# A change to a kernel

A Trainium2 kernel in raw Bass. Each change is traced through the code before it is run; then its result is given, and at the end why.

## The inputs

From the reference program:

~~~python
kernel_name = 'mk_adaln_d1_jaxref_r4_1d2b17'
_drawn_inputs = setup_inputs
def setup_inputs(seed: int=0):
    np.random.seed(seed)
    _w = jnp.asarray
    def _L0_attn_setup():
        import jax, jax.numpy as jnp
        import numpy as np
        HIDDEN = 1024
        HEAD_DIM = 128
        N_Q_HEADS = 32
        N_KV_HEADS = 8
        SLIDING_WINDOW = 256
        ROPE_THETA = 10000.0
        BATCH, SEQ = (1, 512)
        def _rope(t, pos):
            d = t.shape[-1]
            half = d // 2
            inv_freq = ROPE_THETA ** (-jnp.arange(half, dtype=jnp.float32) / half)
            ang = pos[:, None].astype(jnp.float32) * inv_freq[None, :]
            cos = jnp.cos(ang)[None, :, None, :]
            sin = jnp.sin(ang)[None, :, None, :]
            t1, t2 = (t[..., :half], t[..., half:])
            return jnp.concatenate([t1 * cos - t2 * sin, t1 * sin + t2 * cos], axis=-1)
        key = jax.random.key(seed)
        ks = jax.random.split(key, 5)
        w_scale = HIDDEN ** (-0.5)
        return {'x': jax.random.normal(ks[0], (BATCH, SEQ, HIDDEN), jnp.float32), 'wq': jax.random.normal(ks[1], (HIDDEN, N_Q_HEADS * HEAD_DIM), jnp.float32) * w_scale, 'wk': jax.random.normal(ks[2], (HIDDEN, N_KV_HEADS * HEAD_DIM), jnp.float32) * w_scale, 'wv': jax.random.normal(ks[3], (HIDDEN, N_KV_HEADS * HEAD_DIM), jnp.float32) * w_scale, 'wo': jax.random.normal(ks[4], (N_Q_HEADS * HEAD_DIM, HIDDEN), jnp.float32) * w_scale}
    _L0_attn_in = _L0_attn_setup()
    def _L0_ffn_setup():
        import jax, jax.numpy as jnp
        import numpy as np
        N_EXPERTS = 8
        TOP_K = 2
        D_MODEL = 1024
        RANK = 64
        key = jax.random.key(seed)
        k0, k1, k2, k3 = jax.random.split(key, 4)
        inputs = jax.random.normal(k0, (4, 512, D_MODEL), dtype=jnp.float32)
        gate_w = jax.random.normal(k1, (N_EXPERTS, D_MODEL), dtype=jnp.float32) * 0.02
        lora_A = jax.random.normal(k2, (N_EXPERTS, RANK, D_MODEL), dtype=jnp.float32) * 0.02
        lora_B = jax.random.normal(k3, (N_EXPERTS, D_MODEL, RANK), dtype=jnp.float32) * 0.02
        return {'inputs': inputs, 'gate_w': gate_w, 'lora_A': lora_A, 'lora_B': lora_B}
    _L0_ffn_in = _L0_ffn_setup()
    _L0_c = _w((lambda *s: np.random.randn(*s).astype(np.float32) * 0.05)(4, 1024))
    _L0_wmod = _w((lambda *s: np.random.randn(*s).astype(np.float32) * 0.05)(1024, 6 * 1024) * 1024 ** (-0.5))
    _d = {'L0_attn_x': _L0_attn_in['x'], 'L0_attn_wq': _L0_attn_in['wq'], 'L0_attn_wk': _L0_attn_in['wk'], 'L0_attn_wv': _L0_attn_in['wv'], 'L0_attn_wo': _L0_attn_in['wo'], 'L0_ffn_gate_w': _L0_ffn_in['gate_w'], 'L0_ffn_lora_A': _L0_ffn_in['lora_A'], 'L0_ffn_lora_B': _L0_ffn_in['lora_B'], 'L0_c': _L0_c, 'L0_wmod': _L0_wmod}
    _x0 = _d['L0_attn_x']
    _d['L0_attn_x'] = jax.random.normal(jax.random.fold_in(jax.random.key(seed), 1), (4, 512, 1024), dtype=_x0.dtype)
    del _x0
    return _d
def setup_inputs(seed=0):
    import zlib
    import numpy as np
    out = dict(_drawn_inputs(seed))
    spreads = {}
    factors = {'L0_ffn_gate_w': 3.524, 'L0_ffn_lora_A': 3.049, 'L0_ffn_lora_B': 3.055}
    for name, (base, spread) in spreads.items():
        noise = np.random.default_rng([zlib.crc32(name.encode()), seed]).standard_normal(out[name].shape)
        drawn = base * np.exp(spread * noise) if base else spread * noise
        out[name] = jnp.asarray(drawn.astype(out[name].dtype))
    for name, factor in factors.items():
        out[name] = (out[name] * factor).astype(out[name].dtype)
    return out
~~~

## The kernel

This version passes the check below. Parts that the changes do not touch are left out, as marked.

~~~python
from contextlib import ExitStack
import numpy as np
import concourse.bass as bass
from concourse import mybir
F32 = mybir.dt.float32
F32R = mybir.dt.float32r
U32 = mybir.dt.uint32
ALU = mybir.AluOpType
ACT = mybir.ActivationFunctionType
P = 128
BATCH, SEQ, D = 4, 512, 1024
HEADS, KV = 32, 8
GQ = HEADS // KV
HD = 128
WINDOW = 256
KT = D // P
QT = SEQ // P
UNITS = QT * GQ
SCALE = HD ** -0.5
EPS = 1e-5
E, R = 8, 64
ET = E * R // P
TILES = BATCH * QT
FAR = 3.0e38
NEG = -3.0e38
# ... lines 26 to 32 stand in the diff
    half = HD // 2
    inv = (np.float32(10000.0) ** (-np.arange(half, dtype=np.float32) / np.float32(half))).astype(np.float32)
    ang = inv[:, None] * np.arange(SEQ, dtype=np.float32)[None, :]
    cos, sin = np.cos(ang).astype(np.float32), np.sin(ang).astype(np.float32)
    p, j = np.arange(P)[:, None], np.arange(P)[None, :]
    mask = np.zeros((P, 3 * P), np.float32)
    mask[:, :P][~(j > p)] = NEG
    mask[:, 2 * P:][~(j <= p)] = NEG
# ... lines 41 to 47 left out
def adaln_block(nc, x, wq, wk, wv, wo, gate_w, lora_a, lora_b, c, wmod, cos, sin, mask, ident, iota, out):
    x_rows = x.rearrange("b s d -> (b s) d")
    out_rows = out.rearrange("b s d -> (b s) d")
    mod_d = nc.dram_tensor("mod_scratch", (6 * BATCH, D), F32, kind="Internal").ap()
    x1_d = nc.dram_tensor("x1_scratch", (BATCH * SEQ, D), F32, kind="Internal").ap()
    with ExitStack() as top:
        def sb(stack, name, shape, dt=F32):
            return stack.enter_context(nc.sbuf_tensor(name, shape, dt))
        def sem(name):
            return top.enter_context(nc.semaphore(name))
        bank = [top.enter_context(nc.psum_tensor(f"bank{i}", [P, 512], F32)) for i in range(8)]
        ident_t = sb(top, "ident_t", [P, P])
        modT = [sb(top, f"modT{l}", [P, BATCH, 2, KT]) for l in range(2)]
        modcur = sb(top, "modcur", [P, 1, 2, KT])
        barrier = sem("barrier")
        def plain(ins):
            return ins.wait_op(barrier, 5, "sem-ge")
# ... lines 65 to 68 left out
        wm = [sb(p0, f"wm{i}", [P, KT, 512]) for i in range(2)]
        c_rows = sb(p0, "c_rows", [BATCH, D])
        c_sig = sb(p0, "c_sig", [BATCH, D])
        cT = sb(p0, "cT", [P, KT, BATCH])
        mrow = [sb(p0, f"mrow{i}", [BATCH, 512]) for i in range(2)]
        mabs = sb(p0, "mabs", [BATCH, 512])
        msgn = sb(p0, "msgn", [BATCH, 512])
        p0.close()
        NM = 6 * D // 512
        s_wm = [sem(f"s_wm{i}") for i in range(2)]
        s_c0 = sem("s_c0"); s_id = sem("s_id")
        s_sig = sem("s_sig"); s_v0 = sem("s_v0"); s_ct = sem("s_ct"); s_ctc = sem("s_ctc")
        s_mm0 = sem("s_mm0"); s_mr = sem("s_mr"); s_mt = sem("s_mt"); s_mc = sem("s_mc"); s_md = [sem("s_md0"), sem("s_md1")]
        def is_gate(j):
            return (j // 2) % 3 == 2
        def p0_sp(eng):
            eng.dma_start(ident_t[:], ident).then_inc(s_id, 16)
# ... lines 86 to 90 left out
        def p0_act(eng):
            eng.wait_ge(s_c0, 16)
            eng.activation(c_sig[:], c_rows[:], ACT.Exp, scale=-1.0).then_inc(s_sig, 1)
            gates = 0
            for j in range(NM):
                eng.wait_ge(s_mm0, j + 1)
                if not is_gate(j):
# ... lines 98 to 101 left out
                    eng.activation(mrow[j % 2][:], bank[j % 2][0:BATCH, :], ACT.Copy).then_inc(s_mr, 1)
                else:
                    eng.wait_ge(s_v0, v0_done[j])
                    q = j // 2 * BATCH
                    eng.dma_start(mod_d[q:q + BATCH, (j % 2) * 512:(j % 2 + 1) * 512], mrow[j % 2][:]).then_inc(s_md[j % 2], 16)
# ... lines 107 to 112 left out
        def p0_dve(eng):
# ... lines 114 to 118 left out
            eng.tensor_tensor(c_rows[:], c_rows[:], c_sig[:], ALU.mult).then_inc(s_v0, 1)
            eng.wait_ge(s_ct, 1)
            eng.tensor_copy(cT[:], bank[2][:, 0:KT * BATCH].rearrange("p (k b) -> p k b", b=BATCH)).then_inc(s_ctc, 1)
            turned = 0
            for j in range(NM):
                part, half = divmod(j, 2)
                if is_gate(j):
# ... lines 126 to 129 left out
                    acc = bank[j % 2][0:BATCH, :]
                    steps = [
                        lambda: eng.tensor_scalar(mabs[:], acc, -1.0, None, ALU.mult),
                        lambda: eng.tensor_tensor(mabs[:], mabs[:], acc, ALU.max),
                        lambda: eng.tensor_scalar(mabs[:], mabs[:], 0.25, None, ALU.max),
                        lambda: eng.tensor_scalar(msgn[:], acc, 0.0, 2.0, ALU.is_ge, ALU.mult),
                        lambda: eng.tensor_scalar(msgn[:], msgn[:], -1.0, None, ALU.add),
                        lambda: eng.tensor_tensor(mrow[j % 2][:], msgn[:], mabs[:], ALU.mult),
# ... lines 138 to 141 left out
                else:
                    turned += 1
                    eng.wait_ge(s_mt, turned)
                    src = bank[2 + turned % 2][:, 0:4 * BATCH].rearrange("p (k b) -> p b k", b=BATCH)
# ... lines 146 to 148 left out
        def p0_pe(eng):
            eng.wait_ge(s_id, 16)
            eng.wait_ge(s_v0, 3)
            for k in range(KT):
                m = eng.transpose(bank[2][:, k * BATCH:(k + 1) * BATCH], c_rows[:, k * P:(k + 1) * P], ident_t[0:BATCH, 0:BATCH])
# ... lines 154 to 156 left out
            def turn(j):
# ... lines 158 to 165 left out
                for k in range(4):
                    m = eng.transpose(bank[2 + turned % 2][:, k * BATCH:(k + 1) * BATCH], mrow[j % 2][:, k * P:(k + 1) * P],
                                      ident_t[0:BATCH, 0:BATCH])
                m.then_inc(s_mt, 1)
            for j in range(NM):
# ... lines 171 to 176 left out
                for k in range(KT):
                    m = eng.matmul(bank[j % 2][0:BATCH, :], cT[:, k, :], wm[j % 2][:, k, :], start=k == 0, stop=k == KT - 1)
# ... lines 179 to 183 left out
        def sl(pair, f):
            return tuple(f(t) for t in pair)
        def split_pair(stack, name, shape):
            return sb(stack, name + "_hi", shape, F32R), sb(stack, name + "_lo", shape, F32R)
        hT = split_pair(p1, "hT", [P, KT, SEQ])
        acc = sb(p1, "acc", [P, QT, D])
        w_q = split_pair(p1, "w_q", [P, KT, GQ * HD])
        w_k = split_pair(p1, "w_k", [P, KT, HD])
        w_v = split_pair(p1, "w_v", [P, KT, HD])
        w_o = split_pair(p1, "w_o", [P, GQ, D])
        stage = [sb(p1, f"stage{i}", [P, 1024]) for i in range(2)]
        qo = split_pair(p1, "qo", [P, GQ, SEQ])
        kt_ = split_pair(p1, "kt_", [P, SEQ])
        v_ = split_pair(p1, "v_", [P, QT, HD])
        swapped = [sb(p1, f"swapped{i}", [P, SEQ]) for i in range(2)]
        rotated = [sb(p1, f"rotated{i}", [P, SEQ]) for i in range(2)]
        prob = sb(p1, "prob", [P, GQ, 3 * P])
        cos_t = sb(p1, "cos_t", [P, SEQ])
        sin_t = sb(p1, "sin_t", [P, SEQ])
        mask_t = sb(p1, "mask_t", [P, 3 * P])
        nbias = sb(p1, "nbias", [P, UNITS])
        rowsum = sb(p1, "rowsum", [P, UNITS])
        rrow = sb(p1, "rrow", [P, UNITS])
        stats = sb(p1, "stats", [P, QT, 2, 6])
        mv = sb(p1, "mv", [P, QT, 2])
        lnv = sb(p1, "lnv", [P, 6, QT])
        with ExitStack() as a:
            pT = [split_pair(a, f"pT{i}", [P, 3, GQ * P]) for i in range(2)]
        with ExitStack() as a:
            xb = sb(a, "xb", [P, QT, D])
            ga_t = sb(a, "ga_t", [P, D])
        p1.close()
        s_cst = sem("s_cst")
        s_stage = [sem("s_stage0"), sem("s_stage1")]
        s_split = sem("s_split")
        s_proj = sem("s_proj")
        s_wo = sem("s_wo")
        s_act = sem("s_act")
        s_dve = sem("s_dve")
# ... lines 223 to 229 stand in the diff
        s_ln = sem("s_ln"); s_sq = sem("s_sq"); s_xn = sem("s_xn"); s_lnT = sem("s_lnT"); s_lna = sem("s_lna"); s_lnh = sem("s_lnh"); s_h = sem("s_h")
        s_fin = sem("s_fin"); s_acc0 = sem("s_acc0"); s_mc1 = sem("s_mc1")
# ... lines 232 to 238 stand in the diff
            if j == 0 or j == 5:
                w = wv if j == 0 else wk
                return w[:, bass.ds(g * HD, HD)].rearrange("(k p) n -> p k n", p=P), "p (k n) -> p k n", dict(n=HD)
            if j <= 4:
                k = 2 * (j - 1)
                return wq[k * P:(k + 2) * P, bass.ds(g * GQ * HD, GQ * HD)].rearrange("(k p) n -> p k n", p=P), "p (k n) -> p k n", dict(k=2)
            return wo[bass.ds(g * GQ * HD + (j - 6) * HD, HD), :], None, None
        def load_chunk(eng, slot, j, g):
# ... lines 247 to 251 left out
        def p1_sp(eng):
            for t, src in ((cos_t, cos), (sin_t, sin), (mask_t, mask)):
# ... lines 254 to 259 left out
        s_hi = sem("s_hi")
        def chunk(j):
            slot = (1 + j) % 2
            if j == 0:
                dst = sl(w_v, lambda w: w[:])
            elif j <= 4:
                dst = sl(w_q, lambda w: w[:, 2 * (j - 1):2 * j, :])
            elif j == 5:
                dst = sl(w_k, lambda w: w[:])
            else:
                dst = sl(w_o, lambda w: w[:, j - 6, :])
# ... lines 271 to 274 left out
        def act_chunk(eng, n, j):
# ... lines 276 to 278 left out
            elif j == 5:
                eng.wait_ge(s_proj, 6 * n + 2)
            elif j == 6:
                eng.wait_ge(s_wo, 8 * n + 1)
            eng.wait_ge(s_stage[slot], 16 * (5 * n + (1 + j) // 2 + 1))
            eng.activation(dst[0], src, ACT.Copy).then_inc(s_hi, 1)
# ... lines 285 to 288 left out
        def first_chunk(eng, pool):
# ... lines 290 to 293 left out
            else:
                eng.wait_ge(s_stage[slot], 16)
                eng.activation(dst[0], src, ACT.Copy).then_inc(s_hi, 1)
        def p1_pool(eng):
            eng.sem_inc(s_split, 1)
# ... lines 299 to 302 left out
        def mm3(eng, o, st, mv_, start, stop):
            eng.matmul(o, st[0], mv_[0], start=start, stop=False)
            eng.matmul(o, st[0], mv_[1], start=False, stop=False)
            return eng.matmul(o, st[1], mv_[0], start=False, stop=stop)
        def pe_project(eng, n, name, w, cols, bk, waits):
            bank_free(eng, n, name)
            for k in range(KT):
                if k in waits:
                    eng.wait_ge(*waits[k])
                m = mm3(eng, bank[bk][:], sl(w, lambda t: t[:, k, cols]), sl(hT, lambda t: t[:, k, :]), k == 0, k == KT - 1)
            m.then_inc(s_proj, 1)
        def pe_wo(eng, n, half, first_of_bank):
            t, c = divmod(half, 2)
            if half == 0:
                eng.wait_ge(s_ol, QT * n + QT)
            if half >= 2:
                eng.wait_ge(s_wor, 8 * n + half)
            elif first_of_bank is not None:
                first_of_bank(half)
            for h in range(GQ):
# ... lines 323 to 340 stand in the diff
                m = eng.transpose(bank[5 + u % 2][:, b * P:(b + 1) * P], prob[:, u % GQ, b * P:(b + 1) * P], ident_t[:])
            m.then_inc(s_T, 1)
        def pe_values(eng, n, i):
# ... lines 344 to 354 stand in the diff
                if u + LA < UNITS:
# ... lines 356 to 369 stand in the diff
                pe_project(eng, n, "K", w_k, slice(0, HD), 0, waits)
                return
            eng.wait_ge(s_wor, 8 * n + 1)
            eng.wait_ge(*waits[0])
            for k in range(KT):
                eng.wait_ge(s_h, KT * b + k + 1)
                m = mm3(eng, bank[0][:], sl(w_k, lambda t: t[:, k, :]), sl(hT, lambda t: t[:, k, :]), k == 0, k == KT - 1)
            m.then_inc(s_proj, 1)
        def pe_qv(eng, n):
            for h in range(GQ):
                waits = {2 * q: (s_split, 10 * n + 4 + q) for q in range(4)} if h == 0 else {}
                pe_project(eng, n, f"Q{h}", w_q, slice(h * HD, (h + 1) * HD), 1 - h % 2, waits)
            for u in range(LA):
                pe_scores(eng, n, u)
            pe_project(eng, n, "V", w_v, slice(0, HD), 1, {})
        def pe_ln_turn(eng, b1, m_):
            for k in range(KT):
                if k == 0:
                    eng.wait_ge(s_xn, QT * b1 + QT)
                if k >= 2:
                    eng.wait_ge(s_lna, KT * b1 + k - 1)
                for t in range(QT):
                    m = eng.transpose(bank[2 + k % 2][:, t * P:(t + 1) * P], xb[:, t, k * P:(k + 1) * P], ident_t[:])
                m.then_inc(s_lnT, 1)
        def p1_pe(eng):
            eng.sem_inc(s_proj, 1)
            eng.sem_inc(s_wo, 1)
            pe_ln_turn(eng, 0, None)
            with eng.Fori(0, BATCH) as b:
# ... lines 399 to 401 left out
                with eng.Fori(1, KV) as g:
                    n = b * KV + g
                    pe_k(eng, n)
                    for half in range(8):
                        pe_wo(eng, n - 1, half, lambda hf: bank_free(eng, n, f"wo{hf}"))
                    eng.wait_ge(s_wor, 8 * n + 1)
                    pe_qv(eng, n)
                    pe_attention(eng, n)
                n = b * KV + (KV - 1)
                eng.wait_ge(s_split, 10 * n + 12)
                for half in range(6):
                    pe_wo(eng, n, half, None)
# ... lines 414 to 419 stand in the diff
            if r >= 2:
                eng.wait_ge(s_qk, 5 * n + r - 1)
            half = HD // 2
            bk = bank[0 if r % 2 == 0 else 1]
            eng.activation(swapped[slot][0:half, :], bk[half:HD, :], ACT.Copy)
            eng.activation(swapped[slot][half:HD, :], bk[0:half, :], ACT.Copy).then_inc(s_act, 1)
            if r:
                act_chunk(eng, n, 5 + r)
            dst = kt_[0][:] if r == 0 else qo[0][:, r - 1, :]
            eng.wait_ge(s_ra, 5 * n + r + 1)
            eng.activation(dst, rotated[slot][:], ACT.Copy).then_inc(s_rh, 1)
        def act_project(eng, n):
            for j in (0, 1):
                act_chunk(eng, n, j)
            act_rope(eng, n, 0)
            for j in (2, 3, 4, 5):
                act_chunk(eng, n, j)
# ... lines 437 to 450 stand in the diff
                    eng.wait_ge(s_T, UNITS * n + u + 1)
                    if h == 0 and i >= 2:
                        eng.wait_ge(s_pv, QT * n + i - 1)
                    if u == 0 and first is not None:
                        eng.wait_ge(s_x1, 16 * QT * first + 16)
                    nk = len(key_tiles(i))
                    eng.activation(pT[i % 2][0][:, 0:nk, h * P:(h + 1) * P],
                                   bank[5 + u % 2][:, 0:nk * P].rearrange("p (b q) -> p b q", q=P), ACT.Copy).then_inc(s_pth, 1)
                if s < UNITS:
                    w = P * len(key_tiles(s // GQ))
                    tile = prob[:, s % GQ, 0:w]
# ... lines 462 to 473 stand in the diff
        def act_ln(eng, b1):
            eng.wait_ge(s_ln, LN_STEPS * b1 + LN_VAR)
            eng.activation(lnv[:, 1, :], lnv[:, 0, :], ACT.Sqrt).then_inc(s_sq, 1)
            for k in range(KT):
                eng.wait_ge(s_lnT, KT * b1 + k + 1)
                if k == 0:
                    eng.wait_ge(s_mc1, b1 + 1)
                if k >= 2:
                    eng.wait_ge(s_h, KT * b1 + k - 1)
                eng.activation(rotated[k % 2][:], bank[2 + k % 2][:], ACT.Identity, bias=modcur[:, 0, 0, k:k + 1],
                               scale=modcur[:, 0, 1, k:k + 1]).then_inc(s_lna, 1)
                eng.wait_ge(s_lna, KT * b1 + k + 1)
                eng.activation(hT[0][:, k, :], rotated[k % 2][:], ACT.Copy).then_inc(s_lnh, 1)
        def p1_act(eng):
            eng.sem_inc(s_x1, 16)
            act_load_x(eng, 0, range(QT))
            first_chunk(eng, False)
            act_ln(eng, 0)
            with eng.Fori(0, BATCH) as b:
                act_project(eng, KV * b)
                act_attention(eng, KV * b, b)
                with eng.Fori(1, KV) as g:
                    n = b * KV + g
                    act_project(eng, n)
                    act_attention(eng, n, None)
                n = b * KV + (KV - 1)
                act_load_x(eng, (b + 1) % BATCH, range(QT))
                eng.dma_start(ga_t[:], mod_d[bass.ds(2 * BATCH + b, 1), :].partition_broadcast(P) if False else
                              mod_d[bass.ds(2 * BATCH + b, 1), :].broadcast_to([P, D])).then_inc(s_ga, 16)
                act_ln(eng, b + 1)
                act_load_x(eng, b, range(QT))
                for t in range(QT):
                    eng.wait_ge(s_fin, 2 * QT * b + 2 * t + 2)
                    eng.dma_start(x1_d[bass.ds(b * SEQ + t * P, P), :], xb[:, t, :]).then_inc(s_x1, 16)
            eng.wait_ge(s_x1, 16 * TILES + 16)
        LN_VAR = 3 * QT + 1
        def dve_rope(eng, n, r):
            slot = r % 2
            bk = bank[0 if r % 2 == 0 else 1]
            eng.wait_ge(s_proj, 6 * n + 2 + r)
            eng.tensor_tensor(rotated[slot][:], bk[:], cos_t[:], ALU.mult).then_inc(s_dve, 1)
            eng.wait_ge(s_act, 7 * n + r + 1)
            eng.tensor_tensor(swapped[slot][:], swapped[slot][:], sin_t[:], ALU.mult).then_inc(s_rs, 1)
            eng.wait_ge(s_rs, 5 * n + r + 1)
            eng.wait_ge(s_dve, 5 * n + r + 1)
            eng.tensor_tensor(rotated[slot][:], rotated[slot][:], swapped[slot][:], ALU.add).then_inc(s_ra, 1)
            eng.wait_ge(s_rh, 5 * n + r + 1)
            eng.wait_ge(s_ra, 5 * n + r + 1)
            hi, lo = (kt_[0][:], kt_[1][:]) if r == 0 else (qo[0][:, r - 1, :], qo[1][:, r - 1, :])
            eng.tensor_tensor(lo, rotated[slot][:], hi.bitcast(F32), ALU.subtract).then_inc(s_qk, 1)
        def dve_wo(eng, n, half):
            t, cc = divmod(half, 2)
            eng.wait_ge(s_wo, 8 * n + half + 2)
            a = acc[:, t, cc * 512:(cc + 1) * 512]
# ... lines 528 to 548 stand in the diff
                    i, h = divmod(u, GQ)
                    nk = len(key_tiles(i))
                    eng.wait_ge(s_pth, UNITS * n + u + 1)
                    hi, lo = (p[:, 0:nk, h * P:(h + 1) * P] for p in pT[i % 2])
                    eng.tensor_tensor(lo, bank[5 + u % 2][:, 0:nk * P].rearrange("p (b q) -> p b q", q=P), hi.bitcast(F32),
                                      ALU.subtract).then_inc(s_ptl, 1)
# ... lines 555 to 566 stand in the diff
                cnt[0] += 1
                ins.then_inc(semaphore, 1)
            def after():
                eng.wait_ge(semaphore, base + cnt[0])
            for t in range(ntile):
                wait_x(t)
                do(plain(eng.bn_stats(st[:, t, 0, :], xt(t)[:, 0:512])))
                do(eng.bn_stats(st[:, t, 1, :], xt(t)[:, 512:1024]))
                after()
                do(plain(eng.bn_aggr(mv_[:, t, :], st[:, t, :, :].rearrange("p a s -> p (a s)"))))
# ... lines 577 to 581 left out
            do(eng.tensor_tensor(lv[:, 2, :], lv[:, 1, :], lv[:, 1, :], ALU.mult)); after()
            do(eng.tensor_tensor(lv[:, 2, :], lv[:, 2, :], lv[:, 0, :], ALU.mult)); after()
            do(eng.tensor_scalar(lv[:, 2, :], lv[:, 2, :], -0.5, 1.5, ALU.mult, ALU.add)); after()
            do(eng.tensor_tensor(lv[:, 3, :], lv[:, 2, :], lv[:, 1, :], ALU.mult)); after()
            do(eng.tensor_scalar(lv[:, 4, :], mv_[:, :, 0], -1.0, None, ALU.mult)); after()
            do(eng.tensor_tensor(lv[:, 5, :], lv[:, 4, :], lv[:, 3, :], ALU.mult)); after()
            assert cnt[0] == steps, cnt
        def dve_ln(eng, b1, b, xloads, fill, fill2):
            eng.tensor_copy(modcur[:, 0, :, :], modT[0][:, bass.ds(b, 1), :, :].rearrange("p o s k -> p (o s) k")).then_inc(s_mc1, 1)
            ln_ops(eng, lambda t: xb[:, t, :], stats, mv, lnv, LN_STEPS, LN_STEPS * b1, s_ln, QT,
                   lambda t: eng.wait_ge(s_xb[t], 16 * xloads), lambda: eng.wait_ge(s_sq, b1 + 1), fill)
            for t in range(QT):
                eng.tensor_scalar(xb[:, t, :], xb[:, t, :], lnv[:, 3, t:t + 1], lnv[:, 5, t:t + 1], ALU.mult, ALU.add).then_inc(s_xn, 1)
            fill2()
            for k in range(KT):
                eng.wait_ge(s_lnh, KT * b1 + k + 1)
                eng.tensor_tensor(hT[1][:, k, :], rotated[k % 2][:], hT[0][:, k, :].bitcast(F32), ALU.subtract).then_inc(s_h, 1)
        def p1_dve(eng):
            eng.sem_inc(s_v, 1)
            eng.sem_inc(s_wor, 1)
# ... lines 602 to 604 left out
            with eng.Fori(0, BATCH) as b:
                for r in range(1 + GQ):
                    dve_rope(eng, KV * b, r)
                dve_attention(eng, KV * b)
                with eng.Fori(1, KV) as g:
# ... lines 610 to 614 left out
                    for r in range(1, 1 + GQ):
# ... lines 616 to 621 left out
                dve_ln(eng, b + 1, (b + 1) % BATCH, 2 * b + 2, lambda t: dve_wo(eng, n, t), fill2)
                dve_wo(eng, n, 6)
                dve_wo(eng, n, 7)
                eng.wait_ge(s_ga, 16 * b + 16)
                eng.wait_ge(s_wor, 8 * n + 9)
                for t in range(QT):
                    eng.tensor_tensor(acc[:, t, :], acc[:, t, :], ga_t[:], ALU.mult).then_inc(s_fin, 1)
                    eng.wait_ge(s_fin, 2 * QT * b + 2 * t + 1)
                    eng.wait_ge(s_xb[t], 16 * (2 * b + 3))
                    eng.tensor_tensor(xb[:, t, :], xb[:, t, :], acc[:, t, :], ALU.add).then_inc(s_fin, 1)
                eng.wait_ge(s_fin, 2 * QT * b + 2 * QT)
# ... lines 633 to 635 left out
        def tile_slot(buf, t):
            return buf[:, bass.ds(t % SLOTS, 1), :].rearrange("p o d -> p (o d)")
        aT = split_pair(p2, "aT", [P, KT, E * R])
        bT = split_pair(p2, "bT", [P, ET, D])
        gT = split_pair(p2, "gT", [P, KT, E])
        h2 = [split_pair(p2, f"h2{i}", [P, KT, P]) for i in range(2)]
        hf = sb(p2, "hf", [P, KT, P])
        x1 = sb(p2, "x1", [P, SLOTS, D])
        xn2 = sb(p2, "xn2", [P, D])
        gb = sb(p2, "gb", [P, SLOTS, D])
        us = sb(p2, "us", [P, E, R])
        usT = split_pair(p2, "usT", [P, ET, P])
        yo = sb(p2, "yo", [P, D])
        mod2 = [sb(p2, f"mod2{i}", [P, 2, KT]) for i in range(2)]
# ... lines 650 to 661 left out
        a_in = sb(p2, "a_in", [P, ET, D])
        b_in = sb(p2, "b_in", [P, KT, E, R])
        g_in = sb(p2, "g_in", [E, D])
        p2.close()
        t_in = sem("t_in"); t_T = sem("t_T"); t_hi = sem("t_hi"); t_lo = sem("t_lo")
        t_x1 = [sem("t_x10"), sem("t_x11")]; t_gb = [sem("t_gb0"), sem("t_gb1")]
        t_ln = sem("t_ln"); t_sq = sem("t_sq"); t_xn = sem("t_xn"); t_hT = sem("t_hT"); t_aff = sem("t_aff")
        t_h2h = sem("t_h2h"); t_h2 = sem("t_h2"); t_mc = sem("t_mc")
        t_lg = sem("t_lg"); t_GT = sem("t_GT"); t_hfree = sem("t_hfree"); t_ya = sem("t_ya")
        t_U = sem("t_U"); t_G = sem("t_G"); t_gate = sem("t_gate"); t_e = sem("t_e"); t_us = sem("t_us"); t_UT = sem("t_UT")
        t_uh = sem("t_uh"); t_ul = sem("t_ul"); t_Y = sem("t_Y"); t_y = sem("t_y"); t_out = sem("t_out")
        NTURN = KT + 2 * ET + 1
        LN2_STEPS = 3 + 8
        GATE = 9
        def turned_weights():
            for k in range(KT):
                yield [a_in[:, cc, k * P:(k + 1) * P] for cc in range(ET)], sl(aT, lambda a: a[:, k, :]), P
            for cc in range(ET):
                for half in range(2):
                    yield [b_in[:, 4 * half + j, 2 * cc:2 * cc + 2, :].rearrange("p e r -> p (e r)") for j in range(4)], \
                        sl(bT, lambda w: w[:, cc, half * 512:(half + 1) * 512]), P
            yield [g_in[:, k * P:(k + 1) * P] for k in range(KT)], sl(gT, lambda g: g[:].rearrange("p k e -> p (k e)")), E
        def p2_sp(eng):
            eng.dma_start(a_in[:], lora_a.rearrange("(c e) r d -> (e r) c d", e=2)).then_inc(t_in, 16)
            for e in range(E):
# ... lines 687 to 692 stand in the diff
            eng.dma_start(tile_slot(gb, t), mod_d[bass.ds(5 * BATCH + t % TILES // QT, 1), :].broadcast_to([P, D])).then_inc(t_gb[slot], 16)
        def tile_pairs(eng, body):
            with eng.Fori(0, TILES // 2 - 1) as q:
                for z in range(2):
                    body(2 * q + 1 + z, (1 + z) % 2, q + (1 if z == 0 else 2))
        def p2_act_ln(eng, t, slot):
            eng.wait_ge(t_ln, LN2_STEPS * t + 4)
            eng.activation(lnv2[:, 1, :], lnv2[:, 0, :], ACT.Sqrt).then_inc(t_sq, 1)
        def p2_act_h(eng, t, slot):
            for half in range(2):
# ... lines 703 to 706 left out
                for k in range(4 * half, 4 * half + 4):
                    ins = eng.activation(hf[:, k, :], bank[6 + half][:, (k % 4) * P:(k % 4 + 1) * P], ACT.Identity,
                                         bias=mod2[slot][:, 0, k:k + 1], scale=mod2[slot][:, 1, k:k + 1])
                ins.then_inc(t_aff, 1)
            eng.wait_ge(t_aff, 2 * t + 2)
            eng.activation(h2[slot][0][:], hf[:], ACT.Copy).then_inc(t_h2h, 1)
        def p2_act_mid(eng, t):
            eng.wait_ge(t_G, t + 1)
            eng.activation(lgT[:], bank[4][0:E, 0:P], ACT.Copy).then_inc(t_lg, 1)
            eng.wait_ge(t_gate, GATE * t + 4)
            eng.activation(gv[:, 1:2], gv[:, 0:1], ACT.Exp).then_inc(t_e, 1)
# ... lines 718 to 736 stand in the diff
            p2_act_mid(eng, 0)
# ... lines 738 to 758 stand in the diff
            ln_ops(eng, lambda _: x1s, st2, mv2, lnv2, LN2_STEPS, LN2_STEPS * t, t_ln, 1,
                   lambda _: eng.wait_ge(t_x1[slot], 16 * ld), lambda: eng.wait_ge(t_sq, t + 1), lambda _: None)
            if not (isinstance(t, int) and t == 0):
                eng.wait_ge(t_hT, 2 * t)
            eng.tensor_scalar(xn2[:], x1s, lnv2[:, 3, 0:1], lnv2[:, 5, 0:1], ALU.mult, ALU.add).then_inc(t_xn, 1)
        def p2_pool_h(eng, t, slot):
            eng.wait_ge(t_h2h, t + 1)
            plain(eng.tensor_tensor(h2[slot][1][:], hf[:], h2[slot][0][:].bitcast(F32), ALU.subtract)).then_inc(t_h2, 1)
        def p2_dve_gate(eng, t):
# ... lines 768 to 775 left out
            do(plain(eng.max(top8[:], logit[:])))
            do(plain(eng.max_index(idx8[:], top8[:], logit[:])))
# ... lines 778 to 782 left out
            do(eng.tensor_tensor(gv[:, 4:5], gv[:, 3:4], gv[:, 1:2], ALU.mult))
            eng.tensor_scalar(oneh[:, 0, :], iota_t[:], idxf[:, 0:1], gv[:, 3:4], ALU.is_equal, ALU.mult)
            do(eng.tensor_scalar(oneh[:, 1, :], iota_t[:], idxf[:, 1:2], gv[:, 4:5], ALU.is_equal, ALU.mult))
# ... lines 786 to 790 left out
            eng.tensor_tensor(us[:], bank[2 + 0][:].rearrange("p (e r) -> p e r", r=R), wfull[:, :].unsqueeze(2).broadcast_to([P, E, R]),
                              ALU.mult).then_inc(t_us, 1)
        t_wf = sem("t_wf")
# ... lines 794 to 796 left out
        def p2_dve_y(eng, t, slot, ld):
            eng.wait_ge(t_gb[slot], 16 * ld)
            gbs = tile_slot(gb, t)
            for half in range(2):
                cs = slice(half * 512, (half + 1) * 512)
                eng.wait_ge(t_Y, 2 * t + half + 1)
                if half == 0:
                    eng.wait_ge(t_out, 16 * t + 16)
                eng.tensor_tensor(yo[:, cs], bank[half][:], gbs[:, cs], ALU.mult).then_inc(t_y, 1)
        def p2_pool_y(eng, t, slot, ld):
            eng.wait_ge(t_x1[slot], 16 * ld)
            x1s = tile_slot(x1, t)
            for half in range(2):
                cs = slice(half * 512, (half + 1) * 512)
                eng.wait_ge(t_y, 2 * t + half + 3)
                plain(eng.tensor_tensor(yo[:, cs], yo[:, cs], x1s[:, cs], ALU.add)).then_inc(t_ya, 1)
        def p2_pool(eng):
            p2_pool_h(eng, 0, 0)
            p2_pool_h(eng, 1, 1)
            def body(t, slot, ld):
                p2_pool_h(eng, t + 1, 1 - slot)
                p2_pool_y(eng, t - 1, 1 - slot, ld if slot == 1 else ld - 1)
            tile_pairs(eng, body)
            p2_pool_y(eng, TILES - 2, 0, TILES // 2)
            p2_pool_y(eng, TILES - 1, 1, TILES // 2)
        def p2_dve(eng):
# ... lines 823 to 830 left out
            def body(t, slot, ld):
                p2_dve_ln(eng, t + 1, 1 - slot, ld + (1 if slot == 1 else 0))
                p2_dve_gate(eng, t)
                p2_dve_y(eng, t - 1, 1 - slot, ld if slot == 1 else ld - 1)
                p2_dve_u(eng, t)
            tile_pairs(eng, body)
            t = TILES - 1
            p2_dve_gate(eng, t)
            p2_dve_y(eng, t - 1, 0, TILES // 2)
            p2_dve_u(eng, t)
            p2_dve_y(eng, t, 1, TILES // 2)
        def p2_pe(eng):
            eng.wait_ge(t_in, T_IN)
            for n, (src, dst, w) in enumerate(turned_weights()):
                if n >= 2:
                    eng.wait_ge(t_lo, n - 1)
                for j, s in enumerate(src):
                    k = s.shape[0]
                    m = eng.transpose(bank[n % 2][:, j * w:(j + 1) * w], s, ident_t[0:k, 0:k])
                m.then_inc(t_T, 1)
            def turn(t):
# ... lines 852 to 854 left out
                for half in range(2):
                    for k in range(4 * half, 4 * half + 4):
                        m = eng.transpose(bank[6 + half][:, (k % 4) * P:(k % 4 + 1) * P], xn2[:, k * P:(k + 1) * P], ident_t[:])
                    m.then_inc(t_hT, 1)
            def up(t, slot):
                if isinstance(t, int) and t == 0:
                    eng.wait_ge(t_lo, NTURN)
                eng.wait_ge(t_h2, t + 2)
                eng.wait_ge(t_us, t + 1)
                for k in range(KT):
# ... lines 865 to 871 stand in the diff
                m.then_inc(t_U, 1)
            def turn_u(t):
                eng.wait_ge(t_us, t + 2)
                eng.wait_ge(t_ul, t + 1)
                for cc in range(ET):
                    m = eng.transpose(bank[5][:, cc * P:(cc + 1) * P], us[:, 2 * cc:2 * cc + 2, :].rearrange("p e r -> p (e r)"), ident_t[:])
                m.then_inc(t_UT, 1)
            def down(t):
                eng.wait_ge(t_ul, t + 2)
                for half in range(2):
                    eng.wait_ge(t_y, 2 * t + half + 1)
                    for cc in range(ET):
                        m = mm3(eng, bank[half][:], sl(usT, lambda u: u[:, cc, :]), sl(bT, lambda w: w[:, cc, half * 512:(half + 1) * 512]),
# ... lines 885 to 890 left out
            def body(t, slot, ld):
                up(t, slot)
                turn(t + 1)
                down(t - 1)
                turn_u(t)
            tile_pairs(eng, body)
            up(TILES - 1, 1)
            down(TILES - 2)
            turn_u(TILES - 1)
            down(TILES - 1)
        block = top.enter_context(nc.Block())
        @block.sync
        def _(eng):
            p0_sp(eng); phase_end(eng, 0)
            p1_sp(eng)
            for i, s in enumerate(s_stage):
# ... lines 907 to 912 stand in the diff
            p1_pool(eng); phase_end(eng, 1)
            p2_pool(eng)
        @block.scalar
        def _(eng):
            p0_act(eng); phase_end(eng, 0)
            p1_act(eng); phase_end(eng, 1)
            p2_act(eng)
        @block.vector
        def _(eng):
            p0_dve(eng); phase_end(eng, 0)
            p1_dve(eng); phase_end(eng, 1)
            for s, credit in ((t_h2, 1), (t_us, 1), (t_ul, 1), (t_UT, 1), (t_y, 2)):
                eng.sem_inc(s, credit)
# ... lines 926 to 933 left out
def kernel(**inputs):
# ... lines 935 to 942 left out
    args["out"] = nc.dram_tensor("out", (BATCH, SEQ, D), F32, kind="ExternalOutput").ap()
# ... lines 944 to 946 left out
~~~

## The check

Each version is built for the chip and then run in the instruction-level simulator with its race detector on. The run must end, and the outputs must be finite and agree with the reference within bounds. A version can fail by a data race, a semaphore race, a deadlock, NaN or inf, wrong values, a read of memory that it has not written, or a refusal by the build. The simulator fills memory that was never written with NaN and refuses most reads of bytes that still belong to an earlier tile. The race detector takes semaphore waits and drains, with what follows from them, as order. Queue order serves between TensorE's matmuls and transposes, except in the row-tile case below; on another engine it does not order a compute instruction's write after an earlier compute instruction's read, whatever the distance. It also counts as data races, when nothing orders them, two engines on one PSUM bank and 32-partition quadrant, reads included; two matmuls from different row tiles of one tiling mode into one bank and quadrant; and two Pool instructions in which different Q7 cores both read or both write the same 16 partitions, the cores being counted from each operand's start partition. A wait on an engine's compute instruction covers its earlier compute instructions. Most reads of SBUF or PSUM bytes last written under another tensor's name are refused, padding included.

## Change 1, to the kernel above

~~~diff
--- before.py
+++ after.py
@@ -26,7 +26,7 @@
 GROUPS = BATCH * KV
 NC = 10
 FAST_N = 256
-LA = 3
+LA = 4
 def key_tiles(i):
     return list(range(max(0, i - WINDOW // P), i + 1))
 def constants():
@@ -223,7 +223,7 @@
         s_swp = sem("s_swp"); s_rs = sem("s_rs"); s_ra = sem("s_ra"); s_rh = sem("s_rh")
         s_qk = sem("s_qk")
         s_vt = sem("s_vt"); s_vh = sem("s_vh"); s_v = sem("s_v")
-        s_S = sem("s_S"); s_msk = sem("s_msk"); s_exp = sem("s_exp"); s_rl = sem("s_rl"); s_nrm = sem("s_nrm")
+        s_S = sem("s_S"); s_msk = sem("s_msk"); s_exp = sem("s_exp"); s_rl = sem("s_rl"); s_nrm = [sem(f"s_nrm{h}") for h in range(GQ)]
         s_T = sem("s_T"); s_pth = sem("s_pth"); s_ptl = sem("s_ptl"); s_pv = sem("s_pv"); s_oh = sem("s_oh"); s_ol = sem("s_ol")
         s_xb = [sem(f"s_xb{t}") for t in range(QT)]
         s_ga = sem("s_ga"); s_x1 = sem("s_x1")
@@ -232,7 +232,7 @@
         LN_STEPS = 3 * QT + 8
         s_wor = sem("s_wor")
         def bank_free(eng, n, name):
-            before = {"wo1": 1, "Q1": 1, "Q2": 2, "Q3": 3, "V": 4, "VT": 5}
+            before = {"wo1": 1, "Q1": 1, "Q2": 2, "Q3": 3, "V": 4}
             if name in before:
                 eng.wait_ge(s_rs, 5 * n + before[name])
         def chunk_source(j, g):
@@ -323,18 +323,20 @@
                 m = mm3(eng, bank[1 - half % 2][:], sl(qo, lambda q: q[:, h, t * P:(t + 1) * P]),
                         sl(w_o, lambda w: w[:, h, c * 512:(c + 1) * 512]), h == 0, h == GQ - 1)
             m.then_inc(s_wo, 1)
+        SBANK = [bank[2], bank[3], bank[4], bank[0]]
+        OBANK = [bank[7], bank[1]]
         def pe_scores(eng, n, u):
             i, h = divmod(u, GQ)
             kts = key_tiles(i)
             if i == 0:
                 eng.wait_ge(s_qk, 5 * n + 2 + h)
-            if u >= 3:
-                eng.wait_ge(s_msk, UNITS * n + u - 2)
+            if u >= 4:
+                eng.wait_ge(s_msk, UNITS * n + u - 3)
             cols = max(P * len(kts), FAST_N)
-            mm3(eng, bank[2 + u % 3][:, 0:cols], sl(qo, lambda q: q[:, h, i * P:(i + 1) * P]),
+            mm3(eng, SBANK[u % 4][:, 0:cols], sl(qo, lambda q: q[:, h, i * P:(i + 1) * P]),
                 sl(kt_, lambda k: k[:, kts[0] * P:kts[0] * P + cols]), True, True).then_inc(s_S, 1)
         def pe_turn(eng, n, u):
-            eng.wait_ge(s_nrm, UNITS * n + u + 1)
+            eng.wait_ge(s_nrm[u % GQ], QT * n + u // GQ + 1)
             if u >= 2:
                 eng.wait_ge(s_ptl, UNITS * n + u - 1)
             for b in range(len(key_tiles(u // GQ))):
@@ -344,11 +346,11 @@
             eng.wait_ge(s_ptl, UNITS * n + GQ * (i + 1))
             if i == 0:
                 eng.wait_ge(s_v, n + 2)
-            else:
-                eng.wait_ge(s_ol, QT * n + i)
+            elif i >= 2:
+                eng.wait_ge(s_ol, QT * n + i - 1)
             kts = key_tiles(i)
             for b, kt in enumerate(kts):
-                m = mm3(eng, bank[7][:], sl(v_, lambda v: v[:, kt, :]), sl(pT[i % 2], lambda p: p[:, b, :]), b == 0, b == len(kts) - 1)
+                m = mm3(eng, OBANK[i % 2][:], sl(v_, lambda v: v[:, kt, :]), sl(pT[i % 2], lambda p: p[:, b, :]), b == 0, b == len(kts) - 1)
             m.then_inc(s_pv, 1)
         def pe_attention(eng, n):
             for u in range(UNITS):
@@ -356,14 +358,14 @@
                     pe_scores(eng, n, u + LA)
                 pe_turn(eng, n, u)
                 if u == 1:
-                    bank_free(eng, n, "VT")
                     eng.wait_ge(s_act, 7 * n + 6)
                     for t in range(QT):
-                        m = eng.transpose(bank[0][:, t * P:(t + 1) * P], swapped[1][:, t * P:(t + 1) * P], ident_t[:])
+                        m = eng.transpose(bank[7][:, t * P:(t + 1) * P], swapped[1][:, t * P:(t + 1) * P], ident_t[:])
                     m.then_inc(s_vt, 1)
-                if u % GQ == 1 and u > GQ:
+                if u % GQ == 1 and GQ < u < UNITS - GQ:
                     pe_values(eng, n, u // GQ - 1)
-            pe_values(eng, n, QT - 1)
+            for i in (QT - 2, QT - 1):
+                pe_values(eng, n, i)
         def pe_k(eng, n, b=None):
             waits = {0: (s_split, 10 * n + 2)}
             if b is None:
@@ -414,6 +416,8 @@
                 pe_ln_turn(eng, b + 1, None)
                 for half in range(6, 8):
                     pe_wo(eng, n, half, None)
+        ACT_NORM = ()
+        OUT_STEP = {GQ * i + LA + 7: i for i in range(QT - 2)}
         def act_rope(eng, n, r):
             slot = r % 2
             eng.wait_ge(s_dve, 5 * n + r + 1)
@@ -437,14 +441,14 @@
             for r in range(1, 1 + GQ):
                 act_rope(eng, n, r)
         def act_attention(eng, n, first):
-            for s in range(UNITS + LA + 5):
+            for s in range(UNITS + LA + 1):
                 if s == LA:
                     eng.wait_ge(s_proj, 6 * n + 7)
                     eng.wait_ge(s_qk, 5 * n + 4)
                     eng.activation(swapped[1][:], bank[1][:], ACT.Copy).then_inc(s_act, 1)
                 if s == LA + 3:
                     eng.wait_ge(s_vt, n + 1)
-                    eng.activation(v_[0][:], bank[0][:].rearrange("p (t d) -> p t d", d=HD), ACT.Copy).then_inc(s_act, 1)
+                    eng.activation(v_[0][:], bank[7][:].rearrange("p (t d) -> p t d", d=HD), ACT.Copy).then_inc(s_act, 1)
                 u = s - LA - 1
                 if 0 <= u < UNITS:
                     i, h = divmod(u, GQ)
@@ -462,12 +466,17 @@
                     eng.wait_ge(s_msk, UNITS * n + s + 1)
                     eng.activation(tile, tile, ACT.Exp, bias=nbias[:, s:s + 1], scale=-1.0,
                                    accum_out=rowsum[:, s:s + 1]).then_inc(s_exp, 1)
-                if s >= 10 and (s - 10) % GQ == 0 and (s - 10) // GQ < QT - 1:
-                    act_outputs(eng, n, (s - 10) // GQ)
-            act_outputs(eng, n, QT - 1)
+                if 1 <= s < UNITS + 1 and (s - 1) % GQ in ACT_NORM:
+                    tile = prob[:, (s - 1) % GQ, 0:P * len(key_tiles((s - 1) // GQ))]
+                    eng.wait_ge(s_rl, UNITS * n + s)
+                    eng.activation(tile, tile, ACT.Copy, scale=rrow[:, s - 1:s]).then_inc(s_nrm[(s - 1) % GQ], 1)
+                if s in OUT_STEP:
+                    act_outputs(eng, n, OUT_STEP[s])
+            for i in (QT - 2, QT - 1):
+                act_outputs(eng, n, i)
         def act_outputs(eng, n, i):
             eng.wait_ge(s_pv, QT * n + i + 1)
-            eng.activation(qo[0][:, :, i * P:(i + 1) * P], bank[7][:].rearrange("p (h q) -> p h q", q=P), ACT.Copy).then_inc(s_oh, 1)
+            eng.activation(qo[0][:, :, i * P:(i + 1) * P], OBANK[i % 2][:].rearrange("p (h q) -> p h q", q=P), ACT.Copy).then_inc(s_oh, 1)
         def act_load_x(eng, b, tiles):
             for t in tiles:
                 eng.dma_start(xb[:, t, :], x_rows[bass.ds(b * SEQ + t * P, P), :]).then_inc(s_xb[t], 16)
@@ -528,21 +537,21 @@
             eng.tensor_tensor(a, bank[1 - half % 2][:], a, ALU.add).then_inc(s_wor, 1)
         def dve_outputs(eng, n, i):
             eng.wait_ge(s_oh, QT * n + i + 1)
-            o = bank[7][:].rearrange("p (h q) -> p h q", q=P)
+            o = OBANK[i % 2][:].rearrange("p (h q) -> p h q", q=P)
             eng.tensor_tensor(qo[1][:, :, i * P:(i + 1) * P], o, qo[0][:, :, i * P:(i + 1) * P].bitcast(F32),
                               ALU.subtract).then_inc(s_ol, 1)
         def dve_attention(eng, n):
-            for s in range(UNITS + LA + 5):
+            for s in range(UNITS + LA + 1):
                 if s == LA + 3:
                     eng.wait_ge(s_act, 7 * n + 7)
-                    eng.tensor_tensor(v_[1][:], bank[0][:].rearrange("p (t d) -> p t d", d=HD), v_[0][:].bitcast(F32),
+                    eng.tensor_tensor(v_[1][:], bank[7][:].rearrange("p (t d) -> p t d", d=HD), v_[0][:].bitcast(F32),
                                       ALU.subtract).then_inc(s_v, 1)
                 if s < UNITS:
                     w = P * len(key_tiles(s // GQ))
                     eng.wait_ge(s_S, UNITS * n + s + 1)
                     if s >= GQ:
                         eng.wait_ge(s_T, UNITS * n + s - GQ + 1)
-                    plain(eng.tensor_tensor_reduce(prob[:, s % GQ, 0:w], bank[2 + s % 3][:, 0:w], mask_t[:, 3 * P - w:3 * P], -SCALE, FAR,
+                    plain(eng.tensor_tensor_reduce(prob[:, s % GQ, 0:w], SBANK[s % 4][:, 0:w], mask_t[:, 3 * P - w:3 * P], -SCALE, FAR,
                                              ALU.add, ALU.min, nbias[:, s:s + 1])).then_inc(s_msk, 1)
                 u = s - LA - 1
                 if 0 <= u < UNITS:
@@ -555,12 +564,14 @@
                 if 1 <= s < UNITS + 1:
                     eng.wait_ge(s_exp, UNITS * n + s)
                     eng.reciprocal(rrow[:, s - 1:s], rowsum[:, s - 1:s]).then_inc(s_rl, 1)
-                    eng.wait_ge(s_rl, UNITS * n + s)
-                    tile = prob[:, (s - 1) % GQ, 0:P * len(key_tiles((s - 1) // GQ))]
-                    eng.tensor_scalar(tile, tile, rrow[:, s - 1:s], None, ALU.mult).then_inc(s_nrm, 1)
-                if s >= 10 and (s - 10) % GQ == 0 and (s - 10) // GQ < QT - 1:
-                    dve_outputs(eng, n, (s - 10) // GQ)
-            dve_outputs(eng, n, QT - 1)
+                    if (s - 1) % 4 not in ACT_NORM:
+                        eng.wait_ge(s_rl, UNITS * n + s)
+                        tile = prob[:, (s - 1) % GQ, 0:P * len(key_tiles((s - 1) // GQ))]
+                        eng.tensor_scalar(tile, tile, rrow[:, s - 1:s], None, ALU.mult).then_inc(s_nrm[(s - 1) % 4], 1)
+                if s in OUT_STEP:
+                    dve_outputs(eng, n, OUT_STEP[s])
+            for i in (QT - 2, QT - 1):
+                dve_outputs(eng, n, i)
         def ln_ops(eng, xt, st, mv_, lv, steps, base, semaphore, ntile, wait_x, wait_sq, fill):
             cnt = [0]
             def do(ins):
@@ -687,6 +698,22 @@
                 eng.dma_start(b_in[:, :, e, :], lora_b[e].rearrange("(k p) r -> p k r", p=P)).then_inc(t_in, 16)
             eng.dma_start(g_in[:], gate_w).then_inc(t_in, 16)
             eng.dma_start(iota_t[:], iota).then_inc(t_in, 16)
+        def p2_sp_tiles(eng):
+            eng.sem_inc(t_out, 16)
+            for t in range(3):
+                if t == 2:
+                    eng.wait_ge(t_x1[0], 16)
+                    eng.wait_ge(t_gb[0], 16)
+                p2_load(eng, t, t % 2)
+            def body(t, slot, ld):
+                p2_load(eng, t + 2, slot)
+                p2_store(eng, t - 1)
+            tile_pairs(eng, body)
+            for t in (TILES - 2, TILES - 1):
+                p2_store(eng, t)
+            for s in (t_x1[0], t_gb[0]):
+                eng.wait_ge(s, 16 * (TILES // 2 + 1))
+            eng.wait_ge(t_out, 16 * TILES + 16)
         T_IN = 16 * (3 + E)
         def p2_load(eng, t, slot):
             eng.dma_start(tile_slot(x1, t), x1_d[bass.ds(t % TILES * P, P), :]).then_inc(t_x1[slot], 16)
@@ -718,19 +745,13 @@
         def p2_act_u(eng, t):
             eng.wait_ge(t_UT, t + 2)
             eng.activation(usT[0][:], bank[5][:].rearrange("p (c q) -> p c q", q=P), ACT.Copy).then_inc(t_uh, 1)
-        def p2_act_store(eng, t):
+        def p2_store(eng, t):
             eng.wait_ge(t_ya, 2 * t + 2)
             eng.dma_start(out_rows[bass.ds(t * P, P), :], yo[:]).then_inc(t_out, 16)
         def p2_act(eng):
             for n, (src, dst, w) in enumerate(turned_weights()):
                 eng.wait_ge(t_T, n + 1)
                 eng.activation(dst[0], bank[n % 2][:, 0:w * len(src)], ACT.Copy).then_inc(t_hi, 1)
-            eng.sem_inc(t_out, 16)
-            for t in range(3):
-                if t == 2:
-                    eng.wait_ge(t_x1[0], 16)
-                    eng.wait_ge(t_gb[0], 16)
-                p2_load(eng, t, t % 2)
             p2_act_ln(eng, 0, 0)
             p2_act_h(eng, 0, 0)
             p2_act_ln(eng, 1, 1)
@@ -738,21 +759,14 @@
             p2_act_h(eng, 1, 1)
             p2_act_u(eng, 0)
             def body(t, slot, ld):
-                p2_load(eng, t + 2, slot)
                 p2_act_ln(eng, t + 1, 1 - slot)
                 p2_act_mid(eng, t)
                 p2_act_h(eng, t + 1, 1 - slot)
                 p2_act_u(eng, t)
-                p2_act_store(eng, t - 1)
             tile_pairs(eng, body)
             t = TILES - 1
             p2_act_mid(eng, t)
             p2_act_u(eng, t)
-            p2_act_store(eng, t - 1)
-            p2_act_store(eng, t)
-            for s in (t_x1[0], t_gb[0]):
-                eng.wait_ge(s, 16 * (TILES // 2 + 1))
-            eng.wait_ge(t_out, 16 * TILES + 16)
         def p2_dve_ln(eng, t, slot, ld):
             eng.tensor_copy(mod2[slot][:], modT[1][:, bass.ds(t // QT, 1), :, :].rearrange("p o s k -> p (o s) k")).then_inc(t_mc, 1)
             x1s = tile_slot(x1, t)
@@ -865,7 +879,7 @@
                     m = mm3(eng, bank[4][0:E, 0:P], sl(gT, lambda g: g[:, k, :]), sl(h2[slot], lambda h: h[:, k, :]), k == 0, k == KT - 1)
                 m.then_inc(t_G, 1)
                 for k in range(KT):
-                    if k == 1:
+                    if k == KT // 2:
                         eng.wait_ge(t_lg, t + 1)
                         plain(eng.transpose(bank[3][:, 0:E], lgT[:], ident_t[0:E, 0:E])).then_inc(t_GT, 1)
                     m = mm3(eng, bank[2][:], sl(h2[slot], lambda h: h[:, k, :]), sl(aT, lambda a: a[:, k, :]), k == 0, k == KT - 1)
@@ -907,6 +921,7 @@
                 eng.wait_ge(s, 16 * (5 * GROUPS + 1 - i))
             phase_end(eng, 1)
             p2_sp(eng)
+            p2_sp_tiles(eng)
         @block.gpsimd
         def _(eng):
             phase_end(eng, 0)
~~~

### Trace

1. Hunks in order.
   - `LA` 3→4.
   - `s_nrm` becomes four semaphores.
   - "VT" leaves `bank_free`.
   - Scores rotate over banks 2, 3, 4, 0 with a `s_msk` wait from u=4. Values alternate banks 7 and 1 with a `s_ol` wait from i=2. V transposes move to bank 7.
   - `pe_attention` issues values 2 and 3 after the loop.
   - `ACT_NORM=()`, `OUT_STEP={11:0, 15:1}`. The ACT and DVE attention loops run 21 steps.
   - In phase 2, `p2_load` and the store move from ACT to the sync queue (`p2_sp_tiles`).
   - The `lgT` transpose moves to k=4.

2. Does score u=3 hit bank 0 while Q3's rope still reads it? Q3 projects to `bank[1 - 3 % 2]`, bank 0, and rope r=4 reads it on ACT and DVE. For h=3 `pe_scores` waits `s_qk` ≥ 5n+5, the increment that ends rope 4, which itself follows both reads. Rope 4 does not need V, so issuing score 3 before the V projection makes no cycle in the printed lines.

3. Bank reuse, u≥4: score 4 waits `s_msk` ≥ 16n+1 (mask 0 read bank 2). Score 7 waits 16n+4 (mask 3 read bank 0). Score 15 waits 16n+12 (mask 11). Correct. The next group's K goes to bank 0 with no `bank_free` entry. PE has by then run `pe_turn(15)`, which waits `s_nrm[3]` ≥ 4n+4, and DVE issues that normalisation after mask 15, so bank 0 has been read.

4. Bank 7: VT of group n comes after `pe_wo(n-1, 0)`, which waited `s_ol` ≥ 4(n-1)+4, so outputs 0 and 2 were read. At a batch boundary the same wait stands in the last group. Values 0 wait `s_v` ≥ n+2, after ACT and DVE read VT. Values 2 wait `s_ol` ≥ 4n+1, output 0 read.

5. Bank 1: values 1 carry no `s_ol` wait. The earlier tenant is V, read only by ACT at s=4. PE waited `s_act` ≥ 7n+6 at u=1, which is that copy. Values 3 wait 4n+2. `pe_wo` half 0 into bank 1 waits 4n+4. Ordered.

6. Deadlock by hand.
   - DVE s=4: mask 4 needs `s_T` 1. PE issues score 4 (`s_msk` 1), then turn 0 needs normalisation 0, done at DVE s=1.
   - DVE s=6 needs turn 2, which needs `s_ptl` 1 (s=5) and VT issued, which needs ACT s=4, which needs mask 3.
   - DVE s=7 needs `s_act` 7n+7; ACT s=7 needs VT and exp 6.
   - s=11: output 0 needs values 0, after turn 5, needing `s_ptl` 4 (s=8).
   - s=15: output 1 needs values 1, after turn 9, needing `s_ptl` 8 (s=12).
   - s=17: ACT needs `s_pv` 2, values 1. Last: s=20, ptl 15 needs turn 15 (`s_ptl` 14, s=18).
   No cycle.

7. `qo` tile i is overwritten by output i. Values 0 follow score 9 on PE, and tile 0 is read by scores 0–3. Values 1 follow score 13. `pT[0]` at u=8 waits `s_pv` ≥ 4n+1. `prob` slots wait `s_T` of u-4. `s_nrm[h]` gets four increments a group, matching `QT * n + u // GQ + 1`. All from DVE.

8. Phase 2 buffers. Load t+2 in body t comes after store t-2 in body t-1, which waits `t_ya` ≥ 2(t-2)+2, as on ACT. `SLOTS` is not printed. The first version loaded tile 3 before tile 0 was used, so at least four slots exist. `a_in`, `b_in` and `x1` sit on one `p2` stack, so the earlier load start overwrites no staging. `t_out`: the credit of 16 and one store at a time, since DVE waits 16t+16. Final `t_x1[0]`: tiles 0, 2, …, 16, nine loads, 16·9 matches.

9. Which waits left with the move? On ACT, load 3 came after `p2_act_ln(eng, 1, 1)`, which waits `t_ln` ≥ 11+4. DVE reaches that only after its wait `t_x1[1]` ≥ 16 for tile 1. So load 3, also on `t_x1[1]`, could not start before load 1 had landed and been waited for. On the sync queue the sequence is load 0, load 1, wait `t_x1[0]` ≥ 16 and `t_gb[0]` ≥ 16, load 2, then body(1): `p2_load(eng, 3, 1)` at once. Nothing there waits on `t_x1[1]`.

10. Does anything else order load 1 before load 3? The two waits name loads of tile 0, issued earlier than load 1, so they cover nothing of it. Store 0, with its long wait, comes after load 3. The Trainium skill's DMA page says completion is not FIFO per issuing engine, and that two DMAs in flight on one semaphore let a wait pass on the other's increments. DVE's wait for tile 1, `t_x1[1]` ≥ 16, can therefore be met by load 3 in part. The bytes then read may not have landed.

11. Is that already tolerated for `t_gb[1]`? Gb 3 also followed gb 1 unwaited on ACT. But DVE waits for gb 1 only in body 2, after its wait for x1 of tile 2, issued later on the same queue, if that covers earlier instructions. DVE's x1 wait for tile 1 precedes that for tile 2, so it has no such cover. The explicit wait kept for `t == 2` treats exactly this case for slot 0. Slot 1 relied on ACT's chain.

12. Later loads: load 4 follows store 0, which follows DVE's y(0), after ln(2) waited for x1 of tile 2. Load 5 follows store 1, after ln(3). Only the first reuse of `t_x1[1]` is open.

13. The `lgT` move to k=4: bank 3 against bank 2, `t_lg` comes from ACT after `t_G`. No cycle.

14. The attention rework holds together. The one fault is load 3 incrementing `t_x1[1]` unordered with load 1 and with DVE's wait for 16. A semaphore race is forecast; the remaining doubt is whether the detector orders increments of one DMA queue.

Verdict before the run: it fails with a semaphore race (chance of passing: 27 in 100).

### Result

The version failed with a semaphore race.

~~~text
SemaphoreRace: DVE (I-2340) waits for semaphore $168 t_x11 >= 16, which can be met by SP (I-203) (incremented it to 16) and also by SP (I-232) (incremented it to 32): on hardware the wait may pass after either.
~~~

## Trying a fix

Steps 9 and 10 found it: DVE's `t_x11 >= 16` is tile 1's wait, SP I-203 is load 1 and I-232 the looped load, first load 3. SP must wait for load 1 before the loop; the same wait on `t_gb[1]` mirrors slot 0's pair.

~~~diff
--- before.py
+++ after.py
@@ -706,4 +706,6 @@
                     eng.wait_ge(t_gb[0], 16)
                 p2_load(eng, t, t % 2)
+            eng.wait_ge(t_x1[1], 16)
+            eng.wait_ge(t_gb[1], 16)
             def body(t, slot, ld):
                 p2_load(eng, t + 2, slot)
~~~

Load 3 now starts after both increments of load 1 are complete, so neither can be confused with its own. Loads 0 to 2 need no consumer, so the waits close no cycle. Loads 4 and 5 follow stores 0 and 1, hence DVE's waits for tiles 2 and 3. The remaining risk is a fault hidden behind this one, in the later gate loads on `t_gb` or in the reworked attention. Chance of passing: 82 in 100.

The patched version passed the check.

The run confirms that the two waits before the loop clear the message; the patched version was not run on a chip. The patch cures the fault. The wait on `t_x1[1]` is the cure, and no run tested the wait on `t_gb[1]` alone. It gives up only the overlap of load 3 with the landing of load 1. A wait on the sync queue for `t_ln` ≥ 15 before the loop would also order load 3.

## Why change 1 failed

The rule is that of the Trainium skill's DMA page: two in-flight DMAs that share a semaphore can fill each other's count. A later increment is harmless if it is ordered after the wait, or after the increments that the wait counted. Before the change ACT's `p2_act_ln(eng, 1, 1)` supplied the first order, through `t_ln`. A chip could read stale parts of tile 1.

The trace in hindsight. The forecast was right, decided by steps 9 and 10. Step 8 is false in a detail.

Step 8: tile 3 loaded "before tile 0 was used". In the first version `ln` of tile 0 had already run; only y(0) remained. Step 8 also rests on the unprinted `SLOTS`.

Step 12, "Only the first reuse of `t_x1[1]` is open", leaves `gb` to step 11's proviso "if that covers". In the failing version no printed wait on `t_gb` orders gb 3 after gb 1, nor gb 4 after gb 2. The kernel before the change reused `t_gb` in the same way and passed, so the result does not show the step false. The patched version adds a wait for gb 1 alone and passes with gb 4 still issued without a wait on `t_gb` for gb 2.

The result settles step 14's doubt: the detector does not order two increments from one DMA queue merely because they share it.

To carry over. When DMA issue moves to another engine's queue, list the waits the old queue supplied. Where the waiting engine has no such cover as step 11 considers (an earlier wait for a load issued later on the same queue), check that each load's increment that an earlier wait on the same semaphore does not count is still ordered after that wait, or after the increments that the wait counts.
